# A change to a kernel

A Trainium2 kernel in raw Bass. Each change is traced through the code before it is run; then its result is given, and at the end why.

## The inputs

The reference program's inputs, by name, type and shape:

~~~text
x: float32 [1, 256, 256]
ctx_768: float32 [1, 4096, 192]
L0_xattn_Wq: float32 [256, 1024]
L0_xattn_Wk: float32 [192, 1024]
L0_xattn_Wv: float32 [192, 1024]
L0_xattn_Wo: float32 [1024, 256]
L0_xattn_bo: float32 [256]
L0_attn_w_attn: float32 [256, 288]
L0_attn_w_proj: float32 [256, 256]
L0_ffn_router_w: float32 [256, 8]
L0_ffn_router_b: float32 [8]
L0_ffn_routed_w1: float32 [8, 256, 128]
L0_ffn_routed_w3: float32 [8, 256, 128]
L0_ffn_routed_w2: float32 [8, 128, 256]
L0_ffn_shared_w1: float32 [2, 256, 128]
L0_ffn_shared_w3: float32 [2, 256, 128]
L0_ffn_shared_w2: float32 [2, 128, 256]
~~~

## The kernel

This version passes the check below. Parts that the changes do not touch are left out, as marked.

~~~python
from contextlib import ExitStack
import concourse.bass as bass
import numpy as np
from concourse import mybir
F32 = mybir.dt.float32
F16 = mybir.dt.float16
BF16 = mybir.dt.bfloat16
U32 = mybir.dt.uint32
ALU = mybir.AluOpType
ACT = mybir.ActivationFunctionType
AX_X = mybir.AxisListType.X
P = 128
N = 256
NQ = N // P
D = 256
DC = D // P
M = 4096
CD = 192
HEADS = 16
HD = 64
PAIRS = HEADS // 2
TILES = M // P
CHUNK = 512
CHUNKS = M // CHUNK
GROUP = 4
GROUPS = TILES // GROUP
RESTACK = 1024
RESTACKS = M // RESTACK
PROBS = 8
W_SCALE = 256.0
MAX_UNIT = 64.0
Q_SCALE = float(HD) ** -0.5
EPS = 1e-5
SHD = 16
SH8 = P // SHD
S_SCALE = float(SHD) ** -0.5
MASKED = -1e30
FILLS_0, FILLS = 4, 12
E = 8
ES = 2
EA = E + ES
H = 128
TE = NQ * EA
HEAD = 8
Q_STEP = 8
K_STEP = 9
MAX_STEP = 11
V_STEPS = (17, 19, 21, 23, 25, 29)
V_STEPS_FIRST = (17, 18, 19, 20, 22, 24, 27, 30)
M4_STEP = 27
ROWS_STEP = 29
MAXES = 2 * NQ * CHUNKS
IDENT_CONSTS, ZERO_CONSTS, QK_CONSTS, ALL_CONSTS = 6, 8, 10, 19
MAX_UNITS = float(np.array([MAX_UNIT] * 2, np.float16).view(np.float32)[0])
DVE_HI = (3, 5)
HI_LAG, LO_LAG = 2, 4
O_COLS = 2 * HD + 1
V_COLS = O_COLS + 1
P_SCALE = 64.0
POOL_K, POOL_V = 3, 7
COPIES = 4
A1, B1, A2, B2 = range(4)
def build(nc, x, ctx_main, ctx_tail, w_kv, w_q, w_o, bo, w_sq, w_sk, w_sv, w_proj, router_w,
          router_b, w1, w3, w2, out):
    with ExitStack() as stack:
        def sb(name, shape, dt):
            return stack.enter_context(nc.sbuf_tensor(name, shape, dt))
        def sem(name):
            return stack.enter_context(nc.semaphore(name))
# ... lines 70 to 111 left out
        head_rows = sb("head_rows", [P, SH8], F32)
# ... lines 113 to 119 left out
        sy = sb("sy", [P, NQ, D], F32)
        k_st_f32 = k_st[:, :, :].rearrange("p a m -> p (a m)").bitcast(F32)
        sp = k_st_f32[:, 0:12 * 512].rearrange("p (f n) -> p f n", n=512)
        sk_blocks = k_st_f32[:, 12 * 512:16 * 512].rearrange("p (h n) -> p h n", h=SH8)
        v_flat = v[:, :, :, :].rearrange("p t a n -> p (t a n)")
        yt = sb("yt", [P, DC, N], F32)
# ... lines 126 to 145 left out
        bank = [stack.enter_context(nc.psum_tensor(f"bank{i}", [P, 512], F32)) for i in range(8)]
        score_b = bank[0:2]
        out_b = (bank[2], bank[7])
        kv_b = bank[3:5]
        max_b = bank[5:7]
        x_loaded, bo_loaded, w_tail_loaded = sem("x_loaded"), sem("bo_loaded"), sem("w_tail_loaded")
        w2_loaded = sem("w2_loaded")
# ... lines 153 to 165 left out
        q_stacked = sem("q_stacked")
        scores_ready, probs_ready = sem("scores_ready"), sem("probs_ready")
        hi_ready, lo_ready = sem("hi_ready"), sem("lo_ready")
        lo_odd_ready = sem("lo_odd_ready")
        hi_weighed, lo_weighed = sem("hi_weighed"), sem("lo_weighed")
        out_taken, o_chain = sem("out_taken"), sem("o_chain")
        o_transposed, o_norm_t_ready = sem("o_transposed"), sem("o_norm_t_ready")
        copied = sem("copied")
        o_norm_ready, wo_ready, x_added = sem("o_norm_ready"), sem("wo_ready"), sem("x_added")
        var_ready, std_ready, xn_ready = sem("var_ready"), sem("std_ready"), sem("xn_ready")
        xt_psum, xt_ready = sem("xt_psum"), sem("xt_ready")
        sproj_ready, sproj_taken, sq_taken = sem("sproj_ready"), sem("sproj_taken"), sem("sq_taken")
        s_scores, s_neg, s_exp = sem("s_scores"), sem("s_neg"), sem("s_exp")
        s_pt, s_pt_hi, s_pt_lo, s_pv = sem("s_pt"), sem("s_pt_hi"), sem("s_pt_lo"), sem("s_pv")
        sy_ready, yt_psum, yt_ready, sproj_out = sem("sy_ready"), sem("yt_psum"), sem("yt_ready"), sem("sproj_out")
        var_tile_ready, inv_std_ready, xt3_psum, xt3_ready = sem("var_tile_ready"), sem("inv_std_ready"), sem("xt3_psum"), sem("xt3_ready")
        router_ready, gap_ready, gap_exp = sem("router_ready"), sem("gap_ready"), sem("gap_exp")
        h_ready, silu_ready, gated_ready = sem("h_ready"), sem("silu_ready"), sem("gated_ready")
        expert_out, expert_added = sem("expert_out"), sem("expert_added")
        dve_step = sem("dve_step")
        stored = sem("stored")
        block = stack.enter_context(nc.Block())
        def v_part(g, at):
            return v[:, GROUP * g:GROUP * (g + 1), :, at:at + HD].rearrange("p t a n -> p (t a) n")
        def kv_group(g):
            return kv_b[g % 2][:, :].rearrange("p (t n) -> p t n", n=HD)
        def raw_chunk(j):
            if j < 2:
                flat = probs[:, :, :].rearrange("p b n -> p (b n)")
            else:
                flat = v_f32
            at = (j % 2) * 2 * RESTACK
            return flat[:, at:at + RESTACK], flat[:, at + RESTACK:at + 2 * RESTACK]
        def wait_ctx_split(engine, j):
            engine.wait_ge(ctx_hi_ready, 2 * (j + 1))
            engine.wait_ge(ctx_lo_ready, min(j + 2, 4))
            if j > 0:
                engine.wait_ge(ctx_pool_lo, (1, 2, 4)[j - 1])
        def max_banks(former):
            return (*max_b,) if former else (*max_b, *score_b)
        def copy_buffer(m):
            return probs[:, PROBS - COPIES + m % COPIES, :]
        def wait_copy_used(engine, m):
            if m < CHUNKS - POOL_K:
                engine.wait_ge(k_lo_ready, POOL_K + m + 1)
            else:
                engine.wait_ge(v_lo_ready, POOL_K + m - CHUNKS + 1)
        def wait_lo(engine, p, t, last):
            if not last or t < HEAD:
                engine.wait_ge(lo_ready, p * TILES + t + 1)
            elif t % 2 == 0:
                engine.wait_ge(lo_ready, p * TILES + HEAD + (t - HEAD) // 2 + 1)
            else:
                engine.wait_ge(lo_odd_ready, (t - HEAD) // 2 + 1)
        def tokens(first, count):
            return slice(first, first + count)
        last_wo_b = (kv_b[0], out_b[0])
        def fill(f):
            if f < FILLS_0:
                return f // 2, 0, 4 * (f % 2), 4, P
            f -= FILLS_0
            return f // 4, 1, 2 * (f % 4), 2, 2 * P
        def gated(e):
            return ctx_hi[:, :].bitcast(F32)[:, (e % 16) * P:(e % 16 + 1) * P]
        def spt_of(f):
            if f < 8:
                both = v_flat[:, f * 1024:(f + 1) * 1024]
            else:
                both = (k_hi, k_lo)[(f - 8) // 2][:, ((f - 8) % 2) * 1024:((f - 8) % 2 + 1) * 1024]
            return both[:, 0:512], both[:, 512:1024]
        def repeated(ap, n):
            return ap.rearrange("p (a m) -> p a m", a=1).broadcast_to([ap.shape[0], n, ap.shape[1]])
        @block.sync
        def _(sp_q):
            sp_q.dma_start(x_in[:, :, :], x.rearrange("(h p) d -> p h d", p=P)).then_inc(x_loaded, 16)
            sp_q.dma_start(kv_raw[:, :], w_kv[0]).then_inc(kv_loaded, 16)
            def load_ctx(j):
                sl = tokens(RESTACK * j, RESTACK)
                main, tail = raw_chunk(j)
                sp_q.dma_start(main, ctx_main[:, sl]).then_inc(ctx_loaded[j], 16)
                sp_q.dma_start(tail[0:HD, :], ctx_tail[:, sl]).then_inc(ctx_loaded[j], 16)
                sp_q.dma_start(tail[HD:P, :], ctx_tail[:, sl]).then_inc(ctx_loaded[j], 16)
            load_ctx(0)
            sp_q.dma_start(q_raw[:, :, :], w_q[0]).then_inc(q_loaded, 16)
            load_ctx(1)
            sp_q.dma_start(bo_all[:, :], bo.rearrange("(a d) -> a d", a=1).broadcast_to([P, D])).then_inc(bo_loaded, 16)
            load_ctx(2)
            load_ctx(3)
# ... lines 254 to 257 left out
            def restack(g, parts, former_scores=None):
                sp_q.wait_ge(k_lo_ready, parts)
                sp_q.wait_ge(k_hi_ready, parts)
                if former_scores is not None:
                    sp_q.wait_ge(scores_ready, former_scores)
                sl = tokens(RESTACK * g, RESTACK)
                for rows, to, which, part in (
                    (slice(0, HD), slice(0, HD), A1, k_hi), (slice(0, HD), slice(0, HD), A2, k_hi),
                    (slice(HD, P), slice(HD, P), B1, k_hi), (slice(HD, P), slice(HD, P), B2, k_hi),
                    (slice(0, HD), slice(HD, P), A1, k_lo), (slice(HD, P), slice(0, HD), B1, k_lo),
                ):
                    sp_q.dma_start(k_st[to, which, sl], part[rows, sl]).then_inc(restacked[g], 16)
# ... lines 270 to 285 left out
                def now(value):
                    return sp_q.snap(sp_q.to_reg(value))
# ... lines 288 to 313 left out
            def const(ins):
                made[0] += 1
                ins.then_inc(consts, 1)
                pool.wait_ge(consts, made[0])
# ... lines 318 to 366 left out
            def step(p, t, first=False):
                pool.wait_ge(hi_ready, p * TILES + t + 1)
                if not first:
                    pool.wait_ge(lo_weighed, p * TILES + t + 1 - PROBS)
                pool.tensor_tensor(probs_lo[:, t % PROBS, :], probs[:, t % PROBS, :], probs_hi[:, t % PROBS, :],
                                   ALU.subtract).then_inc(lo_ready, 1)
# ... lines 373 to 381 left out
            def inverse_std(h, count):
                pool.wait_ge(var_tile_ready, count)
                pool.tensor_tensor(inv_std[:, h:h + 1], mean_var[:, h, 1:2], minus_half[:, :],
                                   ALU.pow).then_inc(inv_std_ready, 1)
# ... lines 386 to 392 left out
        def _(act):
# ... lines 394 to 397 left out
            def split_ctx(j):
                act.wait_ge(ctx_loaded[j], 48)
                sl = tokens(RESTACK * j, RESTACK)
                main, tail = raw_chunk(j)
                act.copy(ctx_hi[:, sl], main).then_inc(ctx_hi_ready, 1)
                act.copy(ctx_st[:, sl], tail).then_inc(ctx_hi_ready, 1)
            def step(p, t, first=False, last=False):
                act.wait_ge(scores_ready, p * TILES + t + 1)
                if not first:
                    wait_lo(act, p, t - PROBS, last)
                act.activation(probs[:, t % PROBS, :], score_b[t % 2][:, :], ACT.Exp).then_inc(probs_ready, 1)
                if last or (not first and t in DVE_HI):
                    return
                if not first:
                    act.wait_ge(hi_weighed, p * TILES + t + 1 - PROBS)
                    if t - 1 in DVE_HI:
                        act.wait_ge(hi_ready, p * TILES + t)
                act.activation(probs_hi[:, t % PROBS, :], score_b[t % 2][:, :], ACT.Exp).then_inc(hi_ready, 1)
            def copy(m, psum):
                if m == 0:
                    wait_ctx_split(act, 1)
                if m >= COPIES:
                    wait_copy_used(act, m - COPIES)
                act.activation(copy_buffer(m), psum[:, :], ACT.Copy, scale=1.0 / W_SCALE).then_inc(copied, 1)
            def prepare(n, t, former=True):
                if K_STEP <= t < K_STEP + CHUNKS:
                    c = t - K_STEP
                    act.wait_ge(kv_ready, n * (CHUNKS + GROUPS) + c + 1)
                    if former:
                        act.wait_ge(restacked[c // 2], n * 96)
# ... lines 428 to 433 left out
                if t in steps:
                    values(n, steps.index(t), former)
            def values(n, g, former=True):
                act.wait_ge(kv_ready, n * (CHUNKS + GROUPS) + CHUNKS + g + 1)
                if former:
                    act.wait_ge(lo_weighed, (n - 1) * TILES + GROUP * (g + 1))
                elif g == 0:
                    wait_ctx_split(act, RESTACKS - 1)
                act.activation(v_part(g, HD), kv_group(g), ACT.Copy, scale=1.0 / W_SCALE).then_inc(v_hi_ready, 1)
                if not former and g < POOL_V:
                    copy(CHUNKS - POOL_K + g, kv_b[g % 2])
# ... lines 445 to 454 left out
            with act.Fori(0, PAIRS - 1) as i:
                for t in range(HEAD, TILES):
                    step(i, t)
                    prepare(i + 1, t)
                values(i + 1, GROUPS - 2)
                for t in range(HEAD):
                    step(i + 1, t)
                    if t == 3:
                        values(i + 1, GROUPS - 1)
            for t in range(HEAD, TILES):
                step(PAIRS - 1, t, last=True)
            def take_queries(c, psum, made):
                act.wait_ge(sproj_ready, made)
                act.activation(sq[:, c, :], psum[:, 0:N], ACT.Copy, scale=S_SCALE).then_inc(sq_taken, 1)
            take_queries(0, kv_b[1], 2)
            for f in range(FILLS + 2):
                if f >= 2:
                    act.wait_ge(s_pt, f - 1)
                    act.copy(spt_of(f - 2)[0], bank[3 + f % 2][:, :]).then_inc(s_pt_hi, 1)
                if f < FILLS:
                    _, _, _, heads, keys = fill(f)
                    act.wait_ge(s_neg, f + 1)
                    for h in range(heads):
                        last = act.activation(sp[:, f, h * keys:(h + 1) * keys],
                                              bank[f % 3][:, h * keys:(h + 1) * keys], ACT.Exp,
                                              bias=sneg[:, f, h:h + 1])
                    last.then_inc(s_exp, 1)
                if f == 1:
                    take_queries(1, bank[5], 3)
            for s in range(TE):
                act.wait_ge(h_ready, s + 1)
                if s >= 2:
                    act.wait_ge(gated_ready, s - 1)
                act.activation(act_h[:, s % 2, :], bank[s % 3][:, 0:P], ACT.Silu).then_inc(silu_ready, 1)
        @block.vector
        def _(dve):
            chain = [0]
            def link(ins):
                chain[0] += 1
                ins.then_inc(dve_step, 1)
                dve.wait_ge(dve_step, chain[0])
            def split_weights(n, former=True):
                dve.wait_ge(kv_loaded, n * 16 + 16)
                if former:
                    dve.wait_ge(kv_ready, n * (CHUNKS + GROUPS))
                dve.tensor_scalar(kv_hi[:, :], kv_raw[:, :], W_SCALE, None, ALU.mult).then_inc(w_split, 1)
                dve.wait_ge(w_split, n * 2 + 1)
                dve.scalar_tensor_tensor(kv_lo[:, :], kv_raw[:, :], W_SCALE, kv_hi[:, :],
                                         ALU.mult, ALU.subtract).then_inc(w_split, 1)
            dve.wait_ge(x_loaded, 16)
            for h in range(NQ):
# ... lines 506 to 510 left out
            for h in range(NQ):
                dve.tensor_scalar(xn[:, h, :], x_in[:, h, :], mean_var[:, h, 0:1], inv_std[:, h:h + 1],
                                  ALU.subtract, ALU.mult).then_inc(xn_ready, 1)
            split_weights(0, False)
            dve.wait_ge(xt_psum, 1)
            dve.tensor_copy(xt[:, :, :].rearrange("p c n -> p (c n)"), out_b[0][:, :]).then_inc(xt_ready, 1)
            def split_ctx(j):
                sl = tokens(RESTACK * j, RESTACK)
                dve.wait_ge(ctx_loaded[j], 48)
                dve.wait_ge(ctx_hi_ready, 2 * j + 1)
                main, tail = raw_chunk(j)
                dve.tensor_tensor(ctx_lo[:, sl], main, ctx_hi[:, sl], ALU.subtract).then_inc(ctx_lo_ready, 1)
                if j == 0:
                    dve.wait_ge(ctx_hi_ready, 2)
                    dve.tensor_tensor(ctx_st[HD:P, sl], tail[HD:P, :], ctx_st[HD:P, sl],
                                      ALU.subtract).then_inc(ctx_lo_ready, 1)
            def split_queries(n, former=True):
                dve.wait_ge(q_ready, n + 1)
                if former:
                    dve.wait_ge(max_ready, n * MAXES)
                    dve.wait_ge(q_stacked, n * 6)
                dve.tensor_scalar(q_nat[:, 0, :], kv_b[1][:, 0:N], Q_SCALE, None, ALU.mult).then_inc(q_taken, 1)
                dve.wait_ge(q_taken, n * 2 + 1)
                dve.scalar_tensor_tensor(q_nat[:, 1, :], kv_b[1][:, 0:N], Q_SCALE, q_nat[:, 0, :],
                                         ALU.mult, ALU.subtract).then_inc(q_taken, 1)
            def prepare(n, t, former=True):
                if t == Q_STEP:
                    split_weights(n, former)
                    split_queries(n, former)
                def part_max(j):
                    dve.wait_ge(max_ready, n * MAXES + j + 1)
                    if former and j == 0:
                        dve.wait_ge(max4_ready, n)
                    dve.tensor_reduce(max_part[:, j % 4, j // 4:j // 4 + 1], max_banks(former)[j % len(max_banks(former))][:, :], AX_X,
                                      ALU.max).then_inc(max_taken, 1)
# ... lines 546 to 550 left out
                if K_STEP <= t < K_STEP + (CHUNKS if former else POOL_K):
# ... lines 552 to 556 left out
                    dve.scalar_tensor_tensor(k_lo[:, sl], kv_b[c % 2][:, :], 1.0 / W_SCALE, k_hi[:, sl],
                                             ALU.mult, ALU.subtract).then_inc(k_lo_ready, 1)
                if former and t - 1 in V_STEPS:
                    values(n, V_STEPS.index(t - 1))
                if maxes and former:
                    part_max(2 * (t - MAX_STEP) + 1)
                if t == M4_STEP:
# ... lines 564 to 569 left out
                    dve.tensor_scalar(neg_max[:, :], max4[:, :], -1.0 / MAX_UNIT, float(np.log(P_SCALE)) / MAX_UNIT,
                                      ALU.mult, ALU.add).then_inc(neg_max_ready, 1)
            def values(n, g):
                dve.wait_ge(v_hi_ready, n * GROUPS + g + 1)
                dve.scalar_tensor_tensor(v_part(g, 0), kv_group(g), 1.0 / W_SCALE, v_part(g, HD),
                                         ALU.mult, ALU.subtract).then_inc(v_lo_ready, 1)
            def stack_queries(n, former=True):
                if former:
                    dve.wait_ge(scores_ready, n * TILES)
                dve.wait_ge(q_taken, n * 2 + 2)
                dve.tensor_copy(q_st[0:HD, A1:B2 + 1:2, :], q_nat[0:HD, :, :]).then_inc(q_stacked, 1)
                dve.tensor_copy(q_st[HD:P, B1:B2 + 1:2, :], q_nat[HD:P, :, :]).then_inc(q_stacked, 1)
                dve.tensor_copy(q_st[HD:P, A1, :], q_nat[0:HD, 0, :]).then_inc(q_stacked, 1)
                dve.tensor_copy(q_st[0:HD, B1, :], q_nat[HD:P, 0, :]).then_inc(q_stacked, 1)
                dve.wait_ge(rows_ready, n + 1)
                dve.tensor_copy(q_st[HD:HD + 1, A2, :], max_b[0][HD:HD + 1, 0:N]).then_inc(q_stacked, 1)
                dve.tensor_copy(q_st[0:1, B2, :], max_b[0][0:1, 0:N]).then_inc(q_stacked, 1)
            def take_output(p):
                dve.wait_ge(lo_weighed, p * TILES + TILES)
                dve.wait_ge(x_added, p + 1)
                for a in range(2):
                    dve.tensor_copy(o_parts[:, a, :, :].rearrange("p h n -> p (h n)"),
                                    out_b[a][:, 0:NQ * O_COLS]).then_inc(out_taken, 1)
            def normalise(p):
                dve.wait_ge(out_taken, 2 * p)
                dve.reciprocal(inv_sum[:, :, :, :], o_parts[:, :, :, 2 * HD:2 * HD + 1]).then_inc(o_chain, 1)
                dve.tensor_tensor(o_both[:, :, :, :], o_parts[:, :, :, HD:2 * HD], o_parts[:, :, :, 0:HD],
                                  ALU.add).then_inc(o_chain, 1)
                dve.wait_ge(o_chain, 2 * p)
                dve.wait_ge(x_added, p)
                for a in range(2):
                    ins = dve.tensor_tensor(o_norm[:, :, a, :], o_both[:, a, :, :],
                                            inv_sum[:, a, :, :].broadcast_to([P, NQ, HD]), ALU.mult)
                ins.then_inc(o_norm_ready, 1)
            def take_transposed(p):
                dve.wait_ge(o_transposed, p)
                dve.tensor_copy(o_norm_t[:, :], kv_b[0][:, 0:N]).then_inc(o_norm_t_ready, 1)
            def add_output(p):
                dve.wait_ge(wo_ready, p)
                dve.wait_ge(x_added, p)
                dve.tensor_tensor(xs[:, :, :].rearrange("p h d -> p (h d)"), kv_b[1][:, :],
                                  xs[:, :, :].rearrange("p h d -> p (h d)"), ALU.add).then_inc(x_added, 1)
# ... lines 612 to 662 left out
            def add_and_measure(h, psum):
                link(dve.tensor_tensor(xs[:, h, :], psum[:, 0:D], xs[:, h, :], ALU.add))
                link(dve.bn_stats(stats[:, h, :], xs[:, h, :]))
                link(dve.bn_aggr(mean_var[:, h, :], stats[:, h, :]))
                dve.tensor_scalar(mean_var[:, h, 1:2], mean_var[:, h, 1:2], EPS, None,
                                  ALU.add).then_inc(var_tile_ready, 1)
            def normalise_tile(h, count):
                dve.wait_ge(inv_std_ready, count)
                dve.tensor_scalar(xn[:, h, :], xs[:, h, :], mean_var[:, h, 0:1], inv_std[:, h:h + 1],
                                  ALU.subtract, ALU.mult).then_inc(xn_ready, 1)
            def take_tile(to, h, psum, psum_ready, count, taken):
                dve.wait_ge(psum_ready, count)
                dve.tensor_copy(to[:, :, h * P:(h + 1) * P],
                                psum[:, 0:DC * P].rearrange("p (c n) -> p c n", c=DC)).then_inc(taken, 1)
            dve.wait_ge(x_added, PAIRS)
            for h in range(NQ):
                dve.wait_ge(wo_ready, PAIRS + h)
                add_and_measure(h, last_wo_b[h])
            for h in range(NQ):
                normalise_tile(h, h + 1)
            for h in range(NQ):
                take_tile(xt, h, bank[h], xt_psum, 2 + h, xt_ready)
            dve.wait_ge(sproj_ready, 1)
            dve.wait_ge(consts, ALL_CONSTS)
            dve.tensor_tensor(sk_blocks[:, :, :], repeated(max_b[0][:, 0:N], SH8),
                              head_rows[:, :].rearrange("p (h a) -> p h a", a=1).broadcast_to([P, SH8, N]),
                              ALU.mult).then_inc(sproj_taken, 1)
            dve.memset(sv_hi[:, :, SHD:SHD + 1], 1.0)
            dve.memset(sv_lo[:, :, SHD:SHD + 1], 0.0).then_inc(sproj_taken, 1)
            def take_values():
                dve.wait_ge(sproj_ready, 4)
                sv_psum = max_b[1][:, 0:NQ * SHD].rearrange("p (h n) -> p h n", h=NQ)
                link(dve.tensor_copy(sv_hi[:, :, 0:SHD], sv_psum))
                dve.tensor_tensor(sv_lo[:, :, 0:SHD], sv_psum, sv_hi[:, :, 0:SHD], ALU.subtract).then_inc(sproj_taken, 1)
            def negative_maxima(f):
                heads = fill(f)[3]
                dve.wait_ge(s_scores, f + 1)
                link(dve.tensor_reduce(smax[:, f, 0:heads], bank[f % 3][:, :].rearrange("p (h k) -> p h k", h=heads),
                                       AX_X, ALU.max))
                dve.tensor_scalar(sneg[:, f, 0:heads], smax[:, f, 0:heads], -1.0, float(np.log(P_SCALE)),
                                  ALU.mult, ALU.add).then_inc(s_neg, 1)
            def take_transposes(f):
                hi, lo = spt_of(f)
                dve.wait_ge(s_pt_hi, f + 1)
                dve.tensor_tensor(lo, bank[3 + f % 2][:, :], hi, ALU.subtract).then_inc(s_pt_lo, 1)
            def head_outputs(h):
                dve.wait_ge(s_pv, (FILLS_0, FILLS)[h])
                o = bank[6 + h][:, 0:HEADS * (SHD + 1)].rearrange("p (g n) -> p g n", n=SHD + 1)
                link(dve.reciprocal(sinv[:, h, :], o[:, :, SHD]))
                dve.tensor_tensor(sy[:, h, :].rearrange("p (g n) -> p g n", n=SHD), o[:, :, 0:SHD],
                                  sinv[:, h, :].rearrange("p (g a) -> p g a", a=1).broadcast_to([P, HEADS, SHD]),
                                  ALU.mult).then_inc(sy_ready, 1)
            def top_two(h):
                dve.wait_ge(router_ready, h + 1)
                link(dve.tensor_tensor(logits[:, h, :], bank[6][:, 0:E], router_b_sb[:, :], ALU.add))
                link(dve.max(top8[:, h, :], logits[:, h, :]))
                link(dve.max_index(top_at[:, h, :], top8[:, h, :], logits[:, h, :]))
                dve.tensor_copy(top_no[:, h, :], top_at[:, h, 0:2])
                dve.tensor_tensor(gap[:, h:h + 1], top8[:, h, 1:2], top8[:, h, 0:1], ALU.subtract).then_inc(gap_ready, 1)
            def gate_values(h):
                dve.wait_ge(gap_exp, h + 1)
                link(dve.tensor_scalar(e_gap1[:, h:h + 1], e_gap[:, h:h + 1], 1.0, None, ALU.add))
                link(dve.reciprocal(gate12[:, h, 0:1], e_gap1[:, h:h + 1]))
                link(dve.tensor_tensor(gate12[:, h, 1:2], gate12[:, h, 0:1], e_gap[:, h:h + 1], ALU.mult))
            def spread_gates(h):
                for k, to in enumerate((first_gate, second_gate)):
                    ins = dve.tensor_scalar(to[:, h, :], expert_no[:, :], top_no[:, h, k:k + 1], gate12[:, h, k:k + 1],
                                            ALU.is_equal, ALU.mult)
                link(ins)
                link(dve.tensor_tensor(gates[:, h, :], first_gate[:, h, :], second_gate[:, h, :], ALU.add))
            for f in range(FILLS + 2):
# ... lines 734 to 738 left out
                    take_transposes(f - 2)
                if f == FILLS_0 + 3:
                    head_outputs(0)
                if f == FILLS_0 + 4:
                    take_tile(yt, 0, bank[5], yt_psum, 1, yt_ready)
                if f == FILLS_0 + 5:
                    dve.wait_ge(sproj_out, 1)
                    add_and_measure(0, bank[5])
                if f == FILLS_0 + 6:
                    normalise_tile(0, NQ + 1)
                if f == FILLS_0 + 7:
                    take_tile(xt, 0, bank[5], xt3_psum, 1, xt3_ready)
            head_outputs(1)
            def gate_up(s):
                dve.wait_ge(silu_ready, s + 1)
                dve.tensor_tensor(gated(s), bank[s % 3][:, P:2 * P], act_h[:, s % 2, :], ALU.mult).then_inc(gated_ready, 1)
            def add_expert(s):
                h, e = s // EA, s % EA
                dve.wait_ge(expert_out, s + 1)
                o = bank[3 + s % 2][:, 0:D]
                if e < E:
                    ins = dve.scalar_tensor_tensor(xs[:, h, :], o, gates[:, h, e:e + 1], xs[:, h, :], ALU.mult, ALU.add)
                else:
                    ins = dve.tensor_tensor(xs[:, h, :], o, xs[:, h, :], ALU.add)
                ins.then_inc(expert_added, 1)
                dve.wait_ge(expert_added, s + 1)
            gate_up(0)
            top_two(0)
            gate_up(1)
            take_tile(yt, 1, bank[5], yt_psum, 2, yt_ready)
            gate_values(0)
            gate_up(2)
            spread_gates(0)
            for s in range(TE):
                add_expert(s)
                if s + 3 < TE:
                    gate_up(s + 3)
                if s == 0:
                    dve.wait_ge(sproj_out, 2)
                    add_and_measure(1, bank[5])
                if s == 1:
                    normalise_tile(1, NQ + 2)
                if s == 2:
                    take_tile(xt, 1, bank[5], xt3_psum, 2, xt3_ready)
                if s == 4:
                    top_two(1)
                if s == 5:
                    gate_values(1)
                if s == 6:
                    spread_gates(1)
        @block.tensor
        def _(pe):
            def transposes(to, src, ready, count, done):
                pe.wait_ge(ready, count)
                for c in range(DC):
                    for h in range(NQ):
                        ins = pe.transpose(to[:, c * N + h * P:c * N + (h + 1) * P], src[:, h, c * P:(c + 1) * P], ident[:, :])
                ins.then_inc(done, 1)
            def keep_warm(products, psum):
                for _ in range(products):
                    pe.matmul(psum[:, 0:P], ident_h[:, :], ident_h[:, :], start=True, stop=True)
# ... lines 800 to 803 left out
            def wait_values(groups, pairs=0):
                pe.wait_ge(v_hi_ready, pairs * GROUPS + groups)
                pe.wait_ge(v_lo_ready, pairs * GROUPS + groups)
            def queries(n, former=True):
                pe.wait_ge(q_loaded, n * 16 + 16)
                if former:
                    pe.wait_ge(x_added, n)
                    wait_values(0, n)
                else:
                    pe.wait_ge(xt_ready, 1)
                for c in range(DC):
                    ins = pe.matmul(kv_b[1][:, 0:N], q_raw[:, c, :], xt[:, c, :], start=(c == 0), stop=(c == DC - 1))
                ins.then_inc(q_ready, 1)
            def five(main, tail):
                return ((kv_hi, main, ctx_hi), (kv_hi, main, ctx_lo), (kv_lo, main, ctx_hi),
                        (kv_hi, tail, ctx_st), (kv_lo, tail, ctx_st))
            def keys(n, c, former=True):
# ... lines 821 to 833 left out
                ins.then_inc(kv_ready, 1)
            def values(n, g, former=True):
                if not former:
                    pe.wait_ge(copied, CHUNKS - POOL_K + g - 1)
                elif g < 2:
                    pe.wait_ge(k_lo_ready, n * CHUNKS + CHUNKS - 1 + g)
                else:
                    wait_values(g - 1, n)
                for j in range(GROUP):
                    for s, (w, at, data) in enumerate(five(2 * P, 3 * P)):
                        ins = pe.matmul(kv_b[g % 2][:, j * P:(j + 1) * P], data[:, tokens(P * (GROUP * g + j), P)],
                                        w[:, at:at + P], start=(s == 0), stop=(s == 4))
                ins.then_inc(kv_ready, 1)
            def max_scores(n, j, former=True):
                h, a, c = j % 2, (j // 2) % 2, j // 4
                if a == 0 and h == 0:
                    pe.wait_ge(k_hi_ready, n * CHUNKS + c + 1)
                if j == 0:
                    pe.wait_ge(q_taken, n * 2 + 1)
                banks = len(max_banks(former))
                if j >= banks or former:
                    pe.wait_ge(max_taken, n * MAXES + j - banks + 1)
                r = slice(HD * a, HD * a + HD)
                pe.matmul(max_banks(former)[j % banks][:, :], q_nat[r, 0, h * P:(h + 1) * P], k_hi[r, tokens(CHUNK * c, CHUNK)],
                          start=True, stop=True).then_inc(max_ready, 1)
            def max_rows(n):
                pe.wait_ge(neg_max_ready, n + 1)
                pe.wait_ge(q_taken, n * 2 + 2)
                for a, row in ((0, HD), (1, 0)):
                    for h in range(NQ):
                        ins = pe.matmul(max_b[0][row:row + 1, h * P:(h + 1) * P], neg_max[:, a * 2 + h:a * 2 + h + 1],
                                        ident_h[:, :], start=True, stop=True)
                ins.then_inc(rows_ready, 1)
# ... lines 867 to 886 left out
            def scores(p, t, first=False, last=False):
                if not first or t >= 2:
                    pe.wait_ge(probs_ready if last and t - 2 >= HEAD else hi_ready, p * TILES + t - 1)
                if t % 8 == 0:
                    pe.wait_ge(restacked[t // 8], p * 96 + 96)
                if t == 0:
                    pe.wait_ge(q_stacked, p * 6 + 6)
                sl = tokens(P * t, P)
                for k, (one, two) in enumerate(((A1, A2), (B1, B2))):
                    o = score_b[t % 2][:, k * N:(k + 1) * N]
                    pe.matmul(o, k_st[:, one, sl], q_st[:, one, :], start=True, stop=False)
                    ins = pe.matmul(o, k_st[:, two, sl], q_st[:, two, :], start=False, stop=True)
                ins.then_inc(scores_ready, 1)
            def weigh_hi(p, t, first=False):
                pe.wait_ge(hi_ready, p * TILES + t + 1)
                if t % GROUP == 0:
                    wait_values(t // GROUP + 1, p)
                for a in range(2):
                    if t == 0 and not first:
                        pe.wait_ge(out_taken, 2 * p - 1 + a)
                    for h in range(NQ):
                        at = a * N + h * P
                        ins = pe.matmul(out_b[a][:, h * O_COLS:(h + 1) * O_COLS], probs_hi[:, t % PROBS, at:at + P],
                                        v[:, t, a, 0:O_COLS], start=(t == 0 and h == 0), stop=False)
                ins.then_inc(hi_weighed, 1)
            def weigh_lo(p, t, last=False):
                wait_lo(pe, p, t, last)
                for a in range(2):
                    for h in range(NQ):
                        at = a * N + h * P
                        ins = pe.matmul(out_b[a][:, h * O_COLS + HD:(h + 1) * O_COLS],
                                        probs_lo[:, t % PROBS, at:at + P], v[:, t, a, HD:O_COLS],
                                        start=False, stop=(t == TILES - 1 and h == NQ - 1))
                ins.then_inc(lo_weighed, 1)
            def transpose_output(p, last_values):
                pe.wait_ge(o_norm_ready, p)
                wait_values(-1, last_values)
                for h in range(NQ):
                    ins = pe.transpose(kv_b[0][:, h * P:(h + 1) * P], o_norm[:, h, :, :].rearrange("p a n -> p (a n)"),
                                       ident[:, :])
                ins.then_inc(o_transposed, 1)
            def project_output(p, last_values):
                pe.wait_ge(o_norm_t_ready, p)
                wait_values(0, last_values)
                pe.wait_ge(o_loaded, p * 16)
                for h in range(NQ):
                    ins = pe.matmul(kv_b[1][:, h * D:(h + 1) * D], o_norm_t[:, h * P:(h + 1) * P], o_raw[:, :],
                                    start=True, stop=True)
                ins.then_inc(wo_ready, 1)
# ... lines 936 to 947 left out
            def weigh(p, t, last=False):
                weigh_hi(p, t - HI_LAG)
                weigh_lo(p, t - LO_LAG, last)
            with pe.Fori(0, PAIRS - 1) as i:
                for t in range(HEAD, TILES):
                    scores(i, t)
                    prepare(i + 1, t, lambda: weigh(i, t))
                values(i + 1, GROUPS - 2)
                weigh_hi(i, TILES - 2)
                weigh_lo(i, TILES - 4)
                weigh_lo(i, TILES - 3)
                for t in range(HEAD):
                    scores(i + 1, t)
                    if t == 0:
                        values(i + 1, GROUPS - 1)
                        weigh_hi(i, TILES - 1)
                        weigh_lo(i, TILES - 2)
                    if t == 1:
                        weigh_lo(i, TILES - 1)
                    if t == 4:
                        transpose_output(i + 1, i + 2)
                    if t == 6:
                        project_output(i + 1, i + 2)
                    if t >= HI_LAG:
                        weigh_hi(i + 1, t - HI_LAG)
                    if t >= LO_LAG:
                        weigh_lo(i + 1, t - LO_LAG)
            for t in range(HEAD, TILES):
                scores(PAIRS - 1, t, last=True)
                weigh(PAIRS - 1, t, True)
            weigh_hi(PAIRS - 1, TILES - 2)
            weigh_hi(PAIRS - 1, TILES - 1)
            for t in range(TILES - LO_LAG, TILES):
                weigh_lo(PAIRS - 1, t, True)
            keep_warm(34, max_b[1])
            transpose_output(PAIRS, PAIRS)
            keep_warm(12, max_b[1])
            pe.wait_ge(o_norm_t_ready, PAIRS)
            pe.wait_ge(o_loaded, PAIRS * 16)
            for h in range(NQ):
                pe.matmul(last_wo_b[h][:, 0:D], o_norm_t[:, h * P:(h + 1) * P], o_raw[:, :],
                          start=True, stop=True).then_inc(wo_ready, 1)
            def tile_transposes(psum, src, h, ready, count, done):
                pe.wait_ge(ready, count)
                for c in range(DC):
                    ins = pe.transpose(psum[:, c * P:(c + 1) * P], src[:, h, c * P:(c + 1) * P], ident[:, :])
                ins.then_inc(done, 1)
            keep_warm(36, max_b[1])
            for h in range(NQ):
                tile_transposes(bank[h], xn, h, xn_ready, 3 + h, xt_psum)
            keep_warm(10, max_b[1])
            pe.wait_ge(xt_ready, 3)
            pe.wait_ge(w_tail_loaded, 16 * 8)
            pe.wait_ge(consts, ALL_CONSTS)
            for c in range(DC):
                ins = pe.matmul(max_b[0][:, 0:N], w_sk_sb[:, c, :], xt[:, c, :], start=(c == 0), stop=(c == DC - 1))
            ins.then_inc(sproj_ready, 1)
            def self_queries(f, psum):
                for c in range(DC):
                    ins = pe.matmul(psum[:, 0:N], w_sq_sb[:, c, f * P:(f + 1) * P], xt[:, c, :],
                                    start=(c == 0), stop=(c == DC - 1))
                ins.then_inc(sproj_ready, 1)
            def self_values():
                for h in range(NQ):
                    for c in range(DC):
                        ins = pe.matmul(max_b[1][:, h * SHD:(h + 1) * SHD], xt[:, c, h * P:(h + 1) * P],
                                        w_sv_sb[:, c, :], start=(c == 0), stop=(c == DC - 1))
                ins.then_inc(sproj_ready, 1)
            self_queries(0, kv_b[1])
            def self_scores(f):
                c, tile, h0, heads, nk = fill(f)
                pe.wait_ge(sproj_taken, 1)
                pe.wait_ge(sq_taken, c + 1)
                if f >= 3:
                    pe.wait_ge(s_exp, f - 2)
                pe.matmul(bank[f % 3][:, :], sq[:, c, tile * P:(tile + 1) * P], sk_blocks[:, h0:h0 + heads, 0:nk],
                          start=True, stop=False)
                diagonal = bank[f % 3][:, :].rearrange("p (h k) -> p h k", h=heads)[:, :, nk - P:nk]
                pe.matmul(diagonal, ident_b[:, :], diag4[:, 0:heads, :], start=False, stop=True).then_inc(s_scores, 1)
            def self_transposes(f):
                pe.wait_ge(s_exp, f + 1)
                if f >= 2:
                    pe.wait_ge(s_pt_lo, f - 1)
                for b in range(4):
                    ins = pe.transpose(bank[3 + f % 2][:, b * P:(b + 1) * P], sp[:, f, b * P:(b + 1) * P], ident[:, :])
                ins.then_inc(s_pt, 1)
            def self_weigh(f):
                c, tile, h0, heads, nk = fill(f)
                hi, lo = spt_of(f)
                pe.wait_ge(s_pt_lo, f + 1)
                pe.wait_ge(sproj_taken, 3)
                for h in range(heads):
                    at = (SH8 * c + h0 + h) * (SHD + 1)
                    o = bank[6 + tile][:, at:at + SHD + 1]
                    products = [(part, k, values_part) for k in range(nk // P)
                                for part, values_part in ((hi, sv_hi), (hi, sv_lo), (lo, sv_hi))]
                    for m, (part, k, values_part) in enumerate(products):
                        b = h * (nk // P) + k
                        ins = pe.matmul(o, part[:, b * P:(b + 1) * P], values_part[:, k, :],
                                        start=(m == 0), stop=(m == len(products) - 1))
                ins.then_inc(s_pv, 1)
            def self_project(h):
                pe.wait_ge(yt_ready, h + 1)
                for c in range(DC):
                    ins = pe.matmul(bank[5][:, 0:D], yt[:, c, h * P:(h + 1) * P], w_proj_sb[:, c, :],
                                    start=(c == 0), stop=(c == DC - 1))
                ins.then_inc(sproj_out, 1)
            def route(h):
                pe.wait_ge(xt3_ready, h + 1)
                if h == 1:
                    pe.wait_ge(gap_ready, 1)
                for c in range(DC):
                    ins = pe.matmul(bank[6][:, 0:E], xt[:, c, h * P:(h + 1) * P], router_w_sb[:, c, :],
                                    start=(c == 0), stop=(c == DC - 1))
                ins.then_inc(router_ready, 1)
            def expert_up(s):
                h, e = s // EA, s % EA
                if s < 3:
                    pe.wait_ge(s_exp, FILLS - 2 + s)
                else:
                    pe.wait_ge(gated_ready, s - 2)
                if e == 0:
                    pe.wait_ge(xt3_ready, h + 1)
                for k, w in enumerate((w1_sb, w3_sb)):
                    for c in range(DC):
                        ins = pe.matmul(bank[s % 3][:, k * P:(k + 1) * P], w[:, e, c, :], xt[:, c, h * P:(h + 1) * P],
                                        start=(c == 0), stop=(c == DC - 1))
                ins.then_inc(h_ready, 1)
            def expert_down(s):
                pe.wait_ge(gated_ready, s + 1)
                if s >= 2:
                    pe.wait_ge(expert_added, s - 1)
                pe.matmul(bank[3 + s % 2][:, 0:D], gated(s), w2_sb[:, s % EA, :],
                          start=True, stop=True).then_inc(expert_out, 1)
            for f in range(FILLS + 3):
                if f < FILLS:
                    self_scores(f)
                if f == 1:
                    self_queries(1, bank[5])
                    self_values()
                if 1 <= f <= FILLS:
                    self_transposes(f - 1)
                if f >= 3:
                    self_weigh(f - 3)
                if f == FILLS_0 + 4:
                    tile_transposes(bank[5], sy, 0, sy_ready, 1, yt_psum)
                if f == FILLS_0 + 5:
                    self_project(0)
                if f == FILLS_0 + 7:
                    tile_transposes(bank[5], xn, 0, xn_ready, 5, xt3_psum)
                if f == FILLS:
                    pe.wait_ge(w2_loaded, 16)
                    route(0)
                if f >= FILLS:
                    expert_up(f - FILLS)
            tile_transposes(bank[5], sy, 1, sy_ready, 2, yt_psum)
            for s in range(TE):
                expert_down(s)
                if s + 3 < TE:
                    expert_up(s + 3)
                if s == 0:
                    self_project(1)
                if s == 2:
                    tile_transposes(bank[5], xn, 1, xn_ready, 6, xt3_psum)
                if s == 4:
                    route(1)
def kernel(**inputs):
    import concourse.bacc as _bacc
    from concourse import mybir as _mybir
    from concourse.bass_utils import run_bass_kernel_spmd as _run
    a = {k: np.asarray(v) for k, v in inputs.items()}
    def by_pair(w):
        w = w.reshape(w.shape[0], PAIRS, P).transpose(1, 0, 2)
        return np.concatenate([w, w[-1:]], axis=0)
    wk, wv = by_pair(a["L0_xattn_Wk"]), by_pair(a["L0_xattn_Wv"])
    w_attn = a["L0_attn_w_attn"]
    arrays = {
        "x": a["x"][0],
        "ctx_main": a["ctx_768"][0].T[0:P],
        "ctx_tail": a["ctx_768"][0].T[P:CD],
        "w_kv": np.concatenate([part for w in (wk, wv) for part in (w[:, 0:P], np.concatenate([w[:, P:CD]] * 2, axis=1))], axis=2),
        "w_q": by_pair(a["L0_xattn_Wq"]).reshape(PAIRS + 1, DC, P, P).transpose(0, 2, 1, 3),
        "w_o": a["L0_xattn_Wo"].reshape(PAIRS, P, D),
        "bo": a["L0_xattn_bo"],
        "w_sq": w_attn[:, 0:D],
        "w_sk": np.concatenate([w_attn[:, D:D + SHD]] * SH8, axis=1),
        "w_sv": w_attn[:, D + SHD:D + 2 * SHD],
        "w_proj": a["L0_attn_w_proj"],
        "router_w": a["L0_ffn_router_w"],
        "router_b": a["L0_ffn_router_b"],
        "w1": np.concatenate([a["L0_ffn_routed_w1"], a["L0_ffn_shared_w1"]], axis=0),
        "w3": np.concatenate([a["L0_ffn_routed_w3"], a["L0_ffn_shared_w3"]], axis=0),
        "w2": np.concatenate([a["L0_ffn_routed_w2"], a["L0_ffn_shared_w2"]], axis=0),
    }
    arrays = {f"in_{k}": np.ascontiguousarray(v) for k, v in arrays.items()}
    nc = _bacc.Bacc("TRN2", target_bir_lowering=False, num_devices=1)
    args = [nc.dram_tensor(k, v.shape, _mybir.dt.from_np(v.dtype), kind="ExternalInput").ap() for k, v in arrays.items()]
    out = nc.dram_tensor("out", (N, D), F32, kind="ExternalOutput").ap()
    build(nc, *args, out)
    r = _run(nc, [arrays], core_ids=[0])
    return r.results[0]["out"].reshape(1, N, D)
~~~

## The check

Each version is built for the chip and then run in the instruction-level simulator with its race detector on. The run must end, and the outputs must be finite and agree with the reference within bounds. A version can fail by a data race, a semaphore race, a deadlock, NaN or inf, wrong values, a read of memory that it has not written, or a refusal by the build. The simulator fills memory that was never written with NaN and refuses most reads of bytes that still belong to an earlier tile.

## Change 1, to the kernel above

~~~diff
--- before.py
+++ after.py
@@ -175,6 +175,7 @@
         var_ready, std_ready, xn_ready = sem("var_ready"), sem("std_ready"), sem("xn_ready")
         xt_psum, xt_ready = sem("xt_psum"), sem("xt_ready")
         sproj_ready, sproj_taken, sq_taken = sem("sproj_ready"), sem("sproj_taken"), sem("sq_taken")
+        sk_ready = sem("sk_ready")
         s_scores, s_neg, s_exp = sem("s_scores"), sem("s_neg"), sem("s_exp")
         s_pt, s_pt_hi, s_pt_lo, s_pv = sem("s_pt"), sem("s_pt_hi"), sem("s_pt_lo"), sem("s_pv")
         sy_ready, yt_psum, yt_ready, sproj_out = sem("sy_ready"), sem("yt_psum"), sem("yt_ready"), sem("sproj_out")
@@ -480,7 +481,7 @@
                                               bias=sneg[:, f, h:h + 1])
                     last.then_inc(s_exp, 1)
                 if f == 1:
-                    take_queries(1, bank[5], 3)
+                    take_queries(1, bank[2], 3)
             for s in range(TE):
                 act.wait_ge(h_ready, s + 1)
                 if s >= 2:
@@ -684,9 +685,10 @@
                 take_tile(xt, h, bank[h], xt_psum, 2 + h, xt_ready)
             dve.wait_ge(sproj_ready, 1)
             dve.wait_ge(consts, ALL_CONSTS)
-            dve.tensor_tensor(sk_blocks[:, :, :], repeated(max_b[0][:, 0:N], SH8),
-                              head_rows[:, :].rearrange("p (h a) -> p h a", a=1).broadcast_to([P, SH8, N]),
-                              ALU.mult).then_inc(sproj_taken, 1)
+            for h0, h1, k0, k1 in ((0, SH8 // 2, 0, P), (SH8 // 2, SH8, 0, P), (0, SH8, P, N)):
+                dve.tensor_tensor(sk_blocks[:, h0:h1, k0:k1], repeated(max_b[0][:, k0:k1], h1 - h0),
+                                  head_rows[:, h0:h1].rearrange("p (h a) -> p h a", a=1).broadcast_to([P, h1 - h0, k1 - k0]),
+                                  ALU.mult).then_inc(sk_ready, 1)
             dve.memset(sv_hi[:, :, SHD:SHD + 1], 1.0)
             dve.memset(sv_lo[:, :, SHD:SHD + 1], 0.0).then_inc(sproj_taken, 1)
             def take_values():
@@ -748,7 +750,6 @@
                     normalise_tile(0, NQ + 1)
                 if f == FILLS_0 + 7:
                     take_tile(xt, 0, bank[5], xt3_psum, 1, xt3_ready)
-            head_outputs(1)
             def gate_up(s):
                 dve.wait_ge(silu_ready, s + 1)
                 dve.tensor_tensor(gated(s), bank[s % 3][:, P:2 * P], act_h[:, s % 2, :], ALU.mult).then_inc(gated_ready, 1)
@@ -763,9 +764,9 @@
                 ins.then_inc(expert_added, 1)
                 dve.wait_ge(expert_added, s + 1)
             gate_up(0)
+            head_outputs(1)
             top_two(0)
             gate_up(1)
-            take_tile(yt, 1, bank[5], yt_psum, 2, yt_ready)
             gate_values(0)
             gate_up(2)
             spread_gates(0)
@@ -774,17 +775,19 @@
                 if s + 3 < TE:
                     gate_up(s + 3)
                 if s == 0:
+                    take_tile(yt, 1, bank[5], yt_psum, 2, yt_ready)
+                if s == 1:
                     dve.wait_ge(sproj_out, 2)
                     add_and_measure(1, bank[5])
-                if s == 1:
+                if s == 2:
                     normalise_tile(1, NQ + 2)
-                if s == 2:
+                if s == 3:
                     take_tile(xt, 1, bank[5], xt3_psum, 2, xt3_ready)
-                if s == 4:
+                if s == 5:
                     top_two(1)
-                if s == 5:
+                if s == 6:
                     gate_values(1)
-                if s == 6:
+                if s == 7:
                     spread_gates(1)
         @block.tensor
         def _(pe):
@@ -959,10 +962,10 @@
                 for t in range(HEAD):
                     scores(i + 1, t)
                     if t == 0:
-                        values(i + 1, GROUPS - 1)
                         weigh_hi(i, TILES - 1)
                         weigh_lo(i, TILES - 2)
                     if t == 1:
+                        values(i + 1, GROUPS - 1)
                         weigh_lo(i, TILES - 1)
                     if t == 4:
                         transpose_output(i + 1, i + 2)
@@ -1016,7 +1019,7 @@
             self_queries(0, kv_b[1])
             def self_scores(f):
                 c, tile, h0, heads, nk = fill(f)
-                pe.wait_ge(sproj_taken, 1)
+                pe.wait_ge(sk_ready, min(f + 1, 2) if tile == 0 else 3)
                 pe.wait_ge(sq_taken, c + 1)
                 if f >= 3:
                     pe.wait_ge(s_exp, f - 2)
@@ -1035,7 +1038,7 @@
                 c, tile, h0, heads, nk = fill(f)
                 hi, lo = spt_of(f)
                 pe.wait_ge(s_pt_lo, f + 1)
-                pe.wait_ge(sproj_taken, 3)
+                pe.wait_ge(sproj_taken, 2)
                 for h in range(heads):
                     at = (SH8 * c + h0 + h) * (SHD + 1)
                     o = bank[6 + tile][:, at:at + SHD + 1]
@@ -1083,7 +1086,7 @@
                 if f < FILLS:
                     self_scores(f)
                 if f == 1:
-                    self_queries(1, bank[5])
+                    self_queries(1, bank[2])
                     self_values()
                 if 1 <= f <= FILLS:
                     self_transposes(f - 1)
@@ -1100,16 +1103,17 @@
                     route(0)
                 if f >= FILLS:
                     expert_up(f - FILLS)
-            tile_transposes(bank[5], sy, 1, sy_ready, 2, yt_psum)
             for s in range(TE):
                 expert_down(s)
                 if s + 3 < TE:
                     expert_up(s + 3)
                 if s == 0:
+                    tile_transposes(bank[5], sy, 1, sy_ready, 2, yt_psum)
+                if s == 1:
                     self_project(1)
-                if s == 2:
+                if s == 3:
                     tile_transposes(bank[5], xn, 1, xn_ready, 6, xt3_psum)
-                if s == 4:
+                if s == 5:
                     route(1)
 def kernel(**inputs):
     import concourse.bacc as _bacc
~~~

### Trace

1. The hunks, in order.
 - A new semaphore `sk_ready`.
 - ACT: `take_queries(1, ...)` reads `bank[2]` instead of `bank[5]`.
 - DVE: the single `sk_blocks` product becomes three, each adding 1 to `sk_ready`. `sproj_taken` loses one increment.
 - DVE: `head_outputs(1)` moves behind `gate_up(0)`.
 - DVE: `take_tile(yt, 1)`, `add_and_measure(1)`, `normalise_tile(1)`, `take_tile(xt, 1)`, `top_two(1)`, `gate_values(1)` and `spread_gates(1)` now run at s = 0, 1, 2, 3, 5, 6, 7.
 - PE: `values(i + 1, GROUPS - 1)` moves from t == 0 to t == 1.
 - PE: `self_scores` waits on `sk_ready`, and `self_weigh` waits for `sproj_taken` 2.
 - PE: `self_queries(1, bank[2])`.
 - PE: the tile 1 transposes, projection, transposes and route run at s = 0, 1, 3, 5.

2. Shapes of the split product. SH8 = 8 and P = 128, so the triples are heads 0:4 keys 0:128, heads 4:8 keys 0:128, and heads 0:8 keys 128:256. Together they cover [8, 256] once. `repeated(max_b[0][:, k0:k1], h1 - h0)` gives [128, 4 or 8, 128], and `head_rows[:, h0:h1]` is broadcast to the same shape. Each has one PSUM input and one SBUF input, as VectorE allows. The source is ready under `sproj_ready` 1 and `consts`.

3. Does each score wait cover what it reads? `fill(0)` = (0, 0, 0, 4, 128) waits 1. `fill(1)` has h0 = 4 and waits 2. `fill(2)` has heads 0:4 and waits 2, and `fill(3)` waits 2. From f = 4 tile is 1 and nk = 256, with wait 3. Each number is the last DVE product that the fill reads. All increments come from one engine whose queue is strict FIFO.

4. Could the third product race with `self_scores(0)`? The matmul reads floats h*256 + 0..127, and the product writes h*256 + 128..255. These interleave without sharing bytes. Would a detector that compared ranges object? The first version already has such a pair. `take_tile(xt, 1, ...)` writes columns 128:256 of both c blocks, while later `expert_up` calls of tile 0 read `xt[:, 1, 0:128]` with nothing between. That version passes, so interleaving alone is not reported.

5. PSUM bank 5 still has DVE reading it in the third product while PE runs on. PE's writes at f = 0..3 go to banks 0, 1, 2, 0 for scores, bank 2 for queries, bank 6 for values and for `self_weigh(0)`, and banks 3 and 4 for transposes. The next bank 5 write is `tile_transposes(bank[5], sy, 0, ...)` at f = 8, behind `sk_ready` 3 at f = 4. Moving the queries off bank 5 is what makes the partial wait sound there.

6. Bank 2 before `self_queries(1, bank[2])`: its last user is `last_wo_b[1]`, read by `add_and_measure(1, ...)` through `link`. DVE then makes `xn_ready` 3, and PE waits for it in `tile_transposes(bank[0], ...)`. After the write, `sproj_ready` reaches 3 and ACT reads. `self_scores(2)` has c = 1 and waits `sq_taken` 2, so it overwrites bank 2 only after that read.
 Is there a cycle? ACT at f = 1 needs `s_neg` 2 before `take_queries(1)`, and that needs `s_scores` 2. PE has issued it before the queries. DVE's f = 2 maxima come later and need `s_scores` 3. The chain ends.

7. `sproj_taken` now counts the memset as 1 and `take_values` as 2. `self_weigh` waits 2, so both `sv` halves and the ones column exist, and `bank[6]` has been read before `self_weigh(0)` overwrites it. No other printed wait names this semaphore. DVE's fill loop start is left out; `take_values` itself waits `sproj_ready` 4, which PE reaches at f = 1 without needing DVE's value step.

8. `values(i + 1, 7)` at t == 1. It waits for `wait_values(6, n)`, groups 0 to 5 of that pair on ACT and DVE, which frees `kv_b[1]` from group 5. ACT's own `values(i + 1, 7)` comes after its step 3, as before.
 Does the wait for `lo_weighed` i*32 + 32 close a circle? PE issues the values and then `weigh_lo(i, 31)` in the same t == 1. That call waits only for `lo_ready`, so no.
 `weigh_hi(i, 31)` now precedes the values, and v group 7 is overwritten only after `lo_weighed` 32. `scores(i + 1, 1)` needs `hi_ready` of the previous pair's 32 tiles, without group 7. `transpose_output` at t = 4 needs 7 groups and uses `kv_b[0]`. `project_output` at t = 6 needs all 8 before writing `kv_b[1]`. For i = 6 the same counts give pair 7. DVE's loop is partly left out. Its group 7 step waits for ACT, which is already bound to step 3, so the later PE issue adds no new edge behind t = 3.

9. `head_outputs(1)` after `gate_up(0)`. `gate_up(0)` needs `silu_ready` 1, thus `h_ready` 1 from PE at f = 12. PE has by then needed `xt3_ready` 1 (DVE f = 11) and `s_exp` 10. DVE's loop to f = 13 is finished before `gate_up(0)`, so PE's later `self_weigh(10)` and `self_weigh(11)` find `s_pt_lo` 12 and give `s_pv` 12. `gated(0)` lies in `ctx_hi`, which no self-attention step reads, as `spt_of` uses v, k_hi and k_lo. Bank 0 is next written by `expert_up(3)` behind `gated_ready` 1. `expert_down(0)` writes bank 3 after `self_weigh(10)` has seen `s_pt_lo` 11.

10. Tail, run by hand.
 - PE s = 0: down(0), up(3), then transposes of sy 1 wait `sy_ready` 2. DVE sets that before its s loop. Bank 5 was freed by `xt3_ready` 1.
 - DVE s = 0: add(0), gate_up(3), then takes yt 1. PE has issued both producers.
 - PE s = 1: down(1) needs `gated_ready` 2, up(4) needs 2, and project needs `yt_ready` 2, which also protects bank 5.
 - DVE s = 1: add(1), gate_up(4), `sproj_out` 2, add_and_measure. `var_tile_ready` becomes 4.
 - DVE s = 2: normalise needs `inv_std_ready` 4 and gives `xn_ready` 2 + 2 + 1 + 1 = 6.
 - PE s = 3: transposes wait 6, and bank 5's reader is before it. DVE s = 3 takes xt, giving `xt3_ready` 2.
 - PE s = 5: route needs that and `gap_ready` 1, so bank 6's first logits are read. DVE s = 5 follows add(5) and gate_up(8), both issued by PE before route.
 - PE s = 7: `expert_up(10)` waits `xt3_ready` 2, already met. `spread_gates(1)` at s = 7 precedes `add_expert(10)`.

11. Pool's order of inverse_std and gap work is partly left out. DVE still produces gap 0, then var 4, then gap 1, the former relative order, so an in-order consumer is not inverted. `link` numbers follow trace order, so moving calls keeps its counts consistent.

12. Forecast: no fault was found on any printed path. The riskiest new access is `self_queries(1, bank[2])`, between the old output read and `self_scores(2)`. It is closed by `pe.wait_ge(sq_taken, c + 1)` behind and the `xn_ready` wait ahead. The remaining doubt is in left-out lines that might wait on `sproj_taken`.

Verdict before the run: it passes the check (chance of passing: 91 in 100).

### Result

The version passed the check.

## Why change 1 passed

A near version failed with a data race:

~~~text
PsumBankConflict: PSUM bank conflict (core 0): PE WRITE(bank5) and the earlier DVE READ(bank5) both use PSUM bank 5, partitions 0-31, and nothing orders them: the earlier instruction is DVE instruction #611 and engine PE is only synchronized with DVE instructions through #610.
Prior Instruction I-1841 : DVE TensorTensor out=[dt.float32@k_st_set+6272:[[8192, 128], [256, 8], [1, 128]]] in=[dt.float32@bank5_set+128:[[512, 128], [0, 8], [1, 128]], dt.float32@head_rows_set:[[8, 128], [1, 8], [0, 128]]] op=AluOpType.mult  update:S[sk_ready]++1
[cut]
~~~

From that version to this one:

~~~diff
--- before.py
+++ after.py
@@ -482,5 +482,5 @@
                     last.then_inc(s_exp, 1)
                 if f == 1:
-                    take_queries(1, bank[5], 3)
+                    take_queries(1, bank[2], 3)
             for s in range(TE):
                 act.wait_ge(h_ready, s + 1)
@@ -1087,10 +1087,10 @@
                     self_scores(f)
                 if f == 1:
-                    self_queries(1, bank[5])
+                    self_queries(1, bank[2])
                     self_values()
+                if 1 <= f <= FILLS:
+                    self_transposes(f - 1)
                 if f >= 3:
                     self_weigh(f - 3)
-                if 1 <= f <= FILLS:
-                    self_transposes(f - 1)
                 if f == FILLS_0 + 4:
                     tile_transposes(bank[5], sy, 0, sy_ready, 1, yt_psum)
~~~

`max_b[0]` is bank 5. The change splits one product into three, and `self_scores(0)` and `self_scores(1)` wait only for `sk_ready` 1 and 2. VectorE may therefore still be reading `max_b[0][:, 128:256]` for the third product when TensorE reaches `self_queries(1, ...)`.

The near version kept `bank[5]` there. Its message names that pair: the TensorE write to bank 5 against DVE #611, with TensorE ordered only through #610. The printed operands identify #611 as the third product: output offset 6272 = 12*512 + 128, and input `bank5_set+128`.

This version uses `self_queries(1, bank[2])` and `take_queries(1, bank[2], 3)`. The next TensorE write to bank 5 is at f = 8, after `self_scores(4)` has waited for `sk_ready` 3. Bank 2 is free beforehand through `xn_ready`, and `self_scores(2)` overwrites it only after `sq_taken` 2. In the earlier kernel, `sproj_taken` 1 followed the single product, so bank 5 was safe.

The rule comes from the message. The Trainium skill's PSUM page agrees: two engines must be kept apart by bank and 32-partition quadrant. The near version also swapped `self_weigh` and `self_transposes`; the message does not involve that order.

On a chip. No chip run of this version is shown, and a pass in the simulator leaves that open.

The trace in hindsight. The forecast was right. Step 5 decided it: it names the third product's pending read of bank 5 and the move of the queries as the protection. Step 6 closes the new use of bank 2.

Step 3 is false where it says "Each number is the last DVE product that the fill reads": `fill(2)` takes heads 0:4 and keys 0:128, which is product 1, yet it waits for 2. The wait is stronger than needed.

Steps 7, 8 and 11 lean on partly left-out lines of the VectorE fill loop, VectorE's loop over the pairs and Pool's order. The pass settles those doubts for the simulator, as well as step 12's about an unseen wait on `sproj_taken` and step 4's about interleaved ranges.

To carry over. When one read of a PSUM bank is split into several instructions and consumers wait only for the early ones, find the next TensorE write to that bank and check that a wait covering the last split read comes before it.
